# A change to a kernel

A Trainium2 kernel in raw Bass. Each change is traced through the code before it is run; then its result is given, and at the end why.

## The inputs

From the reference program:

~~~python
kernel_name = 'mk_sandwich_d1_jaxref_r4_d12b7d'
~~~

The reference program's inputs, by name, type and shape:

~~~text
L0_attn_query: float32 [8, 1024, 256]
L0_attn_mask: int32 [2, 512]
L0_attn_q_w: float32 [256, 256]
L0_attn_q_b: float32 [256]
L0_attn_k_w: float32 [256, 256]
L0_attn_k_b: float32 [256]
L0_attn_v_w: float32 [256, 256]
L0_attn_v_b: float32 [256]
L0_attn_out_w: float32 [256, 256]
L0_attn_out_b: float32 [256]
L0_ffn_gate_w: float32 [16, 256]
L0_ffn_w_gate: float32 [16, 256, 128]
L0_ffn_w_up: float32 [16, 256, 128]
L0_ffn_w_down: float32 [16, 128, 256]
L0_ffn_sw_gate: float32 [256, 128]
L0_ffn_sw_up: float32 [256, 128]
L0_ffn_sw_down: float32 [128, 256]
~~~

## The kernel

This version passes the check below. Parts that the changes do not touch are left out, as marked.

~~~python
import concourse.bass as bass
from concourse import mybir
from contextlib import ExitStack
BATCHES, SEQ, D = 8, 1024, 256
HEADS = 16
DH = D // HEADS
CH = 128
CHUNKS = SEQ // CH
HALF = SEQ // 2
HC = HALF // CH
KD = D // 128
QUADS = HEADS // 4
STEPS = 2 * QUADS
# ... lines 14 to 19 stand in the diff
GROUP = 512
GROUPS = TOKENS // GROUP
EPS = 1e-5
RSQRT_SEED = 0x5F3759DF
RECIP_SEED = 0x7EF311C7
F32 = mybir.dt.float32
F32R = mybir.dt.float32r
I32 = mybir.dt.int32
ALU = mybir.AluOpType
ACT = mybir.ActivationFunctionType
AX_X = mybir.AxisListType.X
PARTS = [(0, 0), (1, 0), (0, 1)]
JOBS = {
    23: ("XT", 1, 0, None), 24: ("XT", 1, 1, None), 27: ("XT", 1, 2, None), 28: ("XT", 1, 3, None),
}
for _s in range(STEPS):
    JOBS[8 * _s + 1] = ("SH", 0, _s + 1, None)
for _kind, _off, _i, _at in (
        ("OP", -1, 0, (5, 6, 7, 8)), ("OP", -1, 2, (15, 16, 20, 21)),
        ("QK", 1, 0, (29, 30, 31, 32, 35, 36, 37, 38)), ("V", 1, 0, (39, 40, 43, 44, 45, 46, 47, 48)),
        ("QK", 1, 4, (51, 52, 53, 54, 55, 56, 59, 60))):
    for _n, _u in enumerate(_at):
        JOBS[_u] = (_kind, _off, _i + _n // 2, _n % 2)
X_STATS = {0: 0, 2: 1, 5: 2, 6: 3, 7: 4, 8: 5, 9: 6, 10: 7}
A_STATS = {14: (0, 0), 15: (0, 1), 17: (0, 2), 20: (0, 3), 30: (1, 0), 32: (1, 1), 36: (1, 2), 38: (1, 3)}
SPLITS = {39: (0, 0, 0), 46: (0, 1, 0), 3: (-1, 0, 1), 11: (-1, 1, 1)}
RECIPS = {27: (0, 0, 0), 35: (0, 1, 0), 59: (0, 0, 1), 4: (-1, 1, 1)}
SEEDS = {16: "x", 21: "a0", 40: "a1"}
FIRST_JOBS = [("XT", i) for i in range(4)] + [("QK", i) for i in range(8)]
PER_BATCH = {"XT": 4, "QK": 8, "V": 4, "SH": 8, "OP": 4}
def skipped(job, first, last):
    kind, off, i, part = job
    return off == -1 and first or off == 1 and last or last and kind == "SH" and i == STEPS
def wait_apart(engine, semaphore, value, passed):
    engine.wait_ge(semaphore, value)
    engine.sem_inc(passed, 1)
def both_stages(nc, x, x1, wq, wk, wv, wo, biases, ob, ident_dram, out, comb_dram, gate_w, w_gate, w_up, w_down,
                sw_gate, sw_up, sw_down):
    xv = x.rearrange("(n p) d -> p n d", p=CH)
    x1v = x1.rearrange("(n p) d -> p n d", p=CH)
    outv = out.rearrange("(n p) d -> p n d", p=CH)
    GC = GROUP // CH
    WC = 3 * D
    ctx = ExitStack()
    with ctx:
        def sb(name, shape, dt=F32):
            return ctx.enter_context(nc.sbuf_tensor(name, shape, dt))
        def sem(name):
            return ctx.enter_context(nc.semaphore(name))
# ... lines 69 to 72 left out
        x_in = sb("x_in", [128, CHUNKS, D])
# ... lines 74 to 77 left out
        v_quad = [sb("v_quad0", [128, CHUNKS, 4 * VW])]
        qk_stack = [sb(f"qk_stack{q}", [128, 2, 2, SEQ], F32R) for q in range(QUADS - 1)]
        at2 = region()
        v_stage = sb("v_stage", [128, CHUNKS, HEADS, DH])
        v_quad += [sb(f"v_quad{q}", [128, CHUNKS, 4 * VW]) for q in range(1, QUADS)]
        probs_both = sb("probs", [128, 2, 4, HALF])
# ... lines 84 to 92 left out
        def projected(B, m):
            return first_parts if isinstance(B, int) and B == 0 and m == 1 else qk_parts
        def half_of(B, i, w):
            half, n = i // 2 % 2, i % 2
            return projected(B, i // 4)[:, 2 * n + w, half * HALF:(half + 1) * HALF]
        q_stack = [[qk_stack[q][:, p, 0, :] for p in range(2)] for q in range(QUADS)]
        k_stack = [[qk_stack[q][:, p, 1, :] for p in range(2)] for q in range(QUADS)]
        probs = [probs_both[:, i, :, :] for i in range(2)]
# ... lines 101 to 107 left out
        two = sb("two", [128, 1])
# ... lines 109 to 111 left out
        stats = sb("stats", [128, CHUNKS, 6])
        stats_a = [sb(f"stats_a{f}", [128, HC, 6]) for f in range(2)]
        scaled = x_res[:, 0:KD, :]
        mv_x = sb("mv_x", [128, CHUNKS, 2])
        mv_a = [sb(f"mv_a{f}", [128, HC, 2]) for f in range(2)]
        rstd_x = sb("rstd_x", [128, CHUNKS])
        rstd_a = [sb(f"rstd_a{f}", [128, HC]) for f in range(2)]
        newton = sb("newton", [128, CHUNKS])
        newton_a = [sb(f"newton_a{f}", [128, HC]) for f in range(2)]
        var_x = sb("var_x", [128, CHUNKS])
        var_a = [sb(f"var_a{f}", [128, HC]) for f in range(2)]
        w_raw = {n: probs[0][:, i, :].rearrange("p (k d) -> p k d", k=KD) for i, n in enumerate("qkvo")}
        with ExitStack() as banks:
            def pb(name, shape):
                return banks.enter_context(nc.psum_tensor(name, shape, F32))
            st_bank = [pb(f"st_bank{i}", [128, HALF]) for i in range(RING)]
            sm_bank = [pb(f"sm_bank{i}", [128, HALF]) for i in range(RING)]
            o_bank = pb("o_bank", [128, HALF])
            job_bank = pb("job_bank", [128, 512])
        with ExitStack() as banks:
            y_bank = banks.enter_context(nc.psum_tensor("y_bank", [128, GC, D], F32))
            u_last = banks.enter_context(nc.psum_tensor("u_bank1", [128, GROUP], F32))
            g_bank = [banks.enter_context(nc.psum_tensor(f"g_bank{i}", [128, GROUP], F32)) for i in range(2)]
            u_bank = [banks.enter_context(nc.psum_tensor("u_bank0", [128, GROUP], F32)), u_last]
        first_bank = [job_bank, o_bank]
        LATE = 4 * (UNITS * (BATCHES - 1) + 51)
        late_bank = [st_bank[(LATE + i) % RING] for i in range(RING)] + [sm_bank[i] for i in (1, 0, 2)]
        def bank_of(tile):
            return st_bank[tile % RING] if tile < LATE else late_bank[(tile - LATE) % 6]
        passed = {e: sem(f"passed_{e}") for e in ("dve", "pool", "sp")}
        const_loaded = sem("const_loaded")
        stacks_set = sem("stacks_set")
        bias_set = sem("bias_set")
        weights_split = sem("weights_split")
        x_loaded = sem("x_loaded")
        x_normed = sem("x_normed")
        mean_x_ready = sem("mean_x_ready")
        stats_x_done = sem("stats_x_done")
        stats_a_done = sem("stats_a_done")
        seed_chain = sem("seed_chain")
        rstd_chain = sem("rstd_chain")
        op_biased = sem("op_biased")
        mean_a_ready = sem("mean_a_ready")
        res_loaded = sem("res_loaded")
        x1_ready = sem("x1_ready")
        pool_chain = sem("pool_chain")
        x1_stored = sem("x1_stored")
        stack_loaded = [sem(f"stack_loaded{q}") for q in range(QUADS)]
        v_copied = sem("v_copied")
        st_ready = sem("st_ready")
        exp_done = sem("exp_done")
        pv_done = sem("pv_done")
        smax_ready = sem("smax_ready")
        smax_read = sem("smax_read")
        row_max_ready = sem("row_max_ready")
        gathered = sem("gathered")
        recip_begun = sem("recip_begun")
        recip_chain = sem("recip_chain")
        two_set = sem("two_set")
        divided = sem("divided")
        ctx_hi = sem("ctx_hi")
        ctx_split = sem("ctx_split")
        shift_loaded = sem("shift_loaded")
        o_stored = sem("o_stored")
        job_ready = {k: sem(f"{k}_ready") for k in PER_BATCH}
        job_read = {k: sem(f"{k}_read") for k in PER_BATCH}
        job_hi = {k: sem(f"{k}_hi") for k in ("XT", "QK")}
        seed_order = [("x", 0), ("x", 1)]
        for B in range(BATCHES):
            seed_order += ([("x", B + 2)] if B + 2 < BATCHES else []) + [("a0", B), ("a1", B)]
        def seed_no(chain, B):
            return seed_order.index((chain, B))
        def nth(kind, B, i):
            return B * PER_BATCH[kind] + (i + 1)
        GATHER_INC = 16 * 2 * 4
        def split_no(B, f, k):
            return 4 * B + 2 * k + f
        STACK_INC = 16 * (4 * 3 + 2)
        def over(place, used, name, shape, dt=F32):
            return nc.alloc_sbuf_tensor_at(name, shape, dt, offset=place + used)
        W_BYTES = 4 * ALL_E * WC
        w_exp = [over(at0, 0, "f_w_hi", [128, ALL_E, WC], F32R), over(at1, 0, "f_w_lo", [128, ALL_E, WC], F32R)]
        f_w_raw = over(at1, 0, "f_w_raw", [128, ALL_E, WC])
        logits, scores, rest, chosen = [over(at0, W_BYTES + 256 * i, n, [128, GC, EXPERTS])
                                        for i, n in enumerate(("logits", "scores", "rest", "chosen"))]
        comb = over(at1, W_BYTES, "comb", [128, GC, EXPERTS])
        top8 = over(at1, W_BYTES + 256, "top8", [128, GC, TOPK])
        total = over(at1, W_BYTES + 384, "total", [128, GC, 1])
        stats_y = over(at1, W_BYTES + 416, "stats_y", [128, GC, 6])
        mv_y = over(at1, W_BYTES + 512, "mv_y", [128, GC, 2])
        var_y, rstd_y, newton_y = [over(at1, W_BYTES + 544 + 32 * i, n, [128, GC])
                                   for i, n in enumerate(("var_y", "rstd_y", "newton_y"))]
        K = 1024
        fx_in = over(at2, 0, "f_x_in", [128, GC, D])
        x_sq = over(at2, 4 * K, "x_sq", [128, D])
        gate_raw = over(at2, 5 * K, "gate_raw", [EXPERTS, D])
        combT = over(at2, 6 * K, "combT", [EXPERTS, GROUP])
# ... lines 209 to 237 left out
        LAST = BATCHES - 1
# ... lines 239 to 243 left out
        def _(sp):
            sp.dma_start(x_in[:, :, :], xv[:, 0:CHUNKS, :]).then_inc(x_loaded, 16)
# ... lines 246 to 251 left out
            def load_x(B):
                wait_apart(sp, job_ready["XT"], nth("XT", B - 1, 3), passed["sp"])
                sp.dma_start(x_in[:, :, :], xv[:, bass.ds(B * CHUNKS, CHUNKS), :]).then_inc(x_loaded, 16)
            def load_stack(B, q, first):
                m = q // 2
                sp.wait_ge(job_read["QK"], nth("QK", B, 4 * m + 3))
                if not first:
                    sp.wait_ge(st_ready, 4 * (UNITS * (B - 1) + 16 * (q + 1)))
                for j in range(4):
                    h, p, base = 4 * q + j, j // 2, 64 * (j % 2)
                    src = slice(DH * (h % 8), DH * (h % 8) + DH)
                    for rows, pair in ((0, slice(0, 4, 2)), (16, slice(1, 3)), (48, slice(0, 4, 3))):
                        sp.dma_start(qk_stack[q][base + rows:base + rows + DH, p, :, :].bitcast(F32),
                                     projected(B, m)[src, pair, :].bitcast(F32)).then_inc(stack_loaded[q], 16)
# ... lines 266 to 268 left out
            def load_shift(B, s):
                q, f = (s // 2) % QUADS, s % 2
                sp.wait_ge(job_read["SH"], nth("SH", B, s))
                for j in range(4):
                    row = 64 * (j % 2) + 32
                    sp.dma_start(q_stack[q][j // 2][row:row + 1, f * HALF:(f + 1) * HALF].bitcast(F32),
                                 shift_row[f][HC * j:HC * (j + 1), :].bitcast(F32)).then_inc(shift_loaded, 16)
            def gather(B, s):
# ... lines 277 to 279 left out
                sp.wait_ge(o_stored, STEPS * B + s + 1)
# ... lines 281 to 284 left out
            def load_residual(B, f):
                wait_apart(sp, x1_stored, 16 * (2 * B + f + 1), passed["sp"])
                sp.dma_start(x_res[:, :, :], xv[:, bass.ds(B * CHUNKS + f * HC, HC), :]).then_inc(res_loaded, 16)
            def store_x1(B, f):
                wait_apart(sp, x1_ready, 2 * B + f + 2, passed["sp"])
                sp.dma_start(x1v[:, bass.ds(B * CHUNKS + f * HC, HC), :], x_res[:, :, :]).then_inc(x1_stored, 16)
# ... lines 291 to 297 left out
            def load_w(e):
                if e in (0, 6, 12):
                    sp.wait_ge(st_ready, 4 * (UNITS * LAST + 16 * (e // 6 + 1)))
                    sp.wait_ge(pv_done, UNITS * LAST + 16)
# ... lines 302 to 311 left out
            def f_load_x(g):
                sp.wait_ge(x1_stored, 16 * (g + 2))
                if g == 0:
                    sp.wait_ge(v_copied, QUADS * BATCHES)
# ... lines 316 to 319 left out
            def load_cb(g, e):
                if e == 0:
                    wait_apart(sp, E["comb_stored"], 16 * (g + 1), f_passed["sp"])
                    if g == 0:
                        sp.wait_ge(st_ready, 4 * UNITS * BATCHES)
                n = EXPERTS * g + e
                if not (isinstance(n, int) and n < 4):
# ... lines 327 to 329 left out
            def load_res(g):
                wait_apart(sp, E["out_stored"], 16 * (g + 1), f_passed["sp"])
                if g == 0:
                    sp.wait_ge(ctx_split, 4 * BATCHES)
# ... lines 334 to 378 left out
                    sp.wait_ge(E["xT_ready"], KD)
                    sp.wait_ge(E["sq_ready"], GC)
                    f_load_x(1)
                gather(b, 6)
                if not last:
                    load_shift(b, 8)
            for b in range(BATCHES):
                batch(b, b == 0, b == BATCHES - 1, b == BATCHES - 2)
            store_comb(0)
            for e in range(4):
                load_cb(0, e)
            gather(LAST, 7)
            load_residual(LAST, 0)
            def group(g, first, last):
                for e in range(EXPERTS):
                    if not (first and e < 4):
                        load_cb(g, e)
                    if g == 1 and e == 5:
                        store_x1(LAST, 0)
                        load_residual(LAST, 1)
                    if g == 1 and e == 11:
                        store_x1(LAST, 1)
                    if e == 1 and not first:
                        load_res(g - 1)
                    if e == 9 and not last:
                        wait_apart(sp, E["xT_ready"], KD * (g + 2), f_passed["sp"])
                        wait_apart(sp, E["sq_ready"], GC * (g + 2), f_passed["sp"])
                        if isinstance(g, int):
                            if g + 2 < GROUPS:
                                f_load_x(g + 2)
                        else:
                            f_load_x(g + 2)
                    if e == 12 and not first:
                        store_out(g - 1)
                if not last:
                    store_comb(g + 1)
            for g in range(GROUPS):
                group(g, g == 0, g == GROUPS - 1)
            load_res(GROUPS - 1)
            store_out(GROUPS - 1)
            sp.wait_ge(E["out_stored"], 16 * (GROUPS + 1))
        @block.tensor
# ... lines 421 to 430 stand in the diff
                    pe.wait_ge(smax_read, 4 * UNITS * BATCHES)
                elif tile >= RING:
                    pe.wait_ge(exp_done, tile - RING + 1)
# ... lines 434 to 458 stand in the diff
                        pe.wait_ge(*before.pop(0))
                    before.append((job_read[kind], nth(kind, B, i)))
                parts = (0, 1) if part is None else (part,)
                if kind == "XT":
                    half, k = i // 2, i % 2
                    pe.wait_ge(x_normed, B * CHUNKS + HC * (half + 1))
                    for c in range(HC):
                        last = nc.tensor.transpose(job_bank[:, c * CH:(c + 1) * CH],
                                                   x_in[:, half * HC + c, k * 128:(k + 1) * 128], ident[:, :])
                elif kind == "QK":
                    m, half, n = i // 4, i // 2 % 2, "qk"[i % 2]
                    if part != 1:
                        pe.wait_ge(job_read["XT"], nth("XT", B, 2 * half + 1))
                    for k in parts:
                        for t, (a, w) in enumerate(PARTS):
                            last = mm(job_bank[:, :], w_parts[n][w][:, k, m * 128:(m + 1) * 128],
                                      xT[a][:, k, half * HALF:(half + 1) * HALF],
                                      start=(k == 0 and t == 0), stop=(k == KD - 1 and t == len(PARTS) - 1))
                elif kind == "V":
                    if part != 1:
                        pe.wait_ge(job_read["XT"], nth("XT", B, 3))
                    steps = [(k, a, w) for k in range(KD) for a, w in PARTS]
                    for c in [2 * i + n for n in parts]:
                        for t, (k, a, w) in enumerate(steps):
                            last = mm(job_bank[:, (c % 2) * D:(c % 2 + 1) * D], xT[a][:, k, c * CH:(c + 1) * CH],
                                      w_parts["v"][w][:, k, :], start=(t == 0), stop=(t == len(steps) - 1))
                elif kind == "SH":
                    pe.wait_ge(row_max_ready, nth("SH", B, i))
                    last = nc.tensor.transpose(job_bank[0:4 * HC, 0:CH], row_max[:, :], ident[:, :])
                else:
                    f, h = i // 2, i % 2
                    if part != 1:
                        pe.wait_ge(ctx_split, split_no(B, f, 1) + 1)
                    steps = [(k, a, w) for k in range(KD) for a, w in PARTS]
                    for c in [2 * h + n for n in parts]:
                        for t, (k, a, w) in enumerate(steps):
                            last = mm(job_bank[:, (c % 2) * D:(c % 2 + 1) * D], cT[f][a][:, k, c * CH:(c + 1) * CH],
                                      w_parts["o"][w][:, k, :], start=(t == 0), stop=(t == len(steps) - 1))
                if part != 0:
                    last.then_inc(job_ready[kind], 1)
            READ = {"XT": "xT_read", "LG": "lg_read", "CB": "cbT_read", "GT": "gT_read"}
# ... lines 500 to 510 left out
            def lg(g, par):
                take_bank("LG", g, 0)
                pe.wait_ge(E["xT_read"], KD * (g + 1))
                if isinstance(g, int) and g == 0:
                    pe.wait_ge(E["gT_read"], KD)
                for c in range(GC):
                    at = c * 2 * EXPERTS
                    mm(job_bank[:, at:at + 2 * EXPERTS], fxT[par][0][:, 0, c * CH:(c + 1) * CH],
                       gT_both[:, 0, :], start=True, stop=False, skip_group_check=True)
                    for k in range(KD):
                        mm(job_bank[:, at:at + EXPERTS], fxT[par][1][:, k, c * CH:(c + 1) * CH],
                           gT[0][:, k, :], start=False, stop=False, skip_group_check=True)
                    last = mm(job_bank[:, at:at + 2 * EXPERTS], fxT[par][0][:, 1, c * CH:(c + 1) * CH],
# ... lines 524 to 531 left out
            def gu(g, par, e, first):
                n = ALL_E * g + e
                if first and e < EARLY:
                    pe.wait_ge(E["w_split"], e + 1)
                elif first:
                    pe.wait_ge(E["w_split_late"], e - EARLY + 1)
                if n == 0:
                    pe.wait_ge(exp_done, 4 * UNITS * BATCHES - 4)
                if n == 1:
                    pe.wait_ge(exp_done, 4 * UNITS * BATCHES)
                if e == 0:
                    pe.wait_ge(E["xT_read"], KD * (g + 1))
                if not (isinstance(n, int) and n < 2):
                    pe.wait_ge(E["gated_done"], n - 1)
                i = (e + par) % 2
                steps = [(k, a, b) for k in range(KD) for a, b in PARTS]
                for bank, col in ((g_bank[i], 0), (u_bank[i], D)):
                    for t, (k, a, b) in enumerate(steps):
                        last = mm(bank[:, :], w_exp[b][:, e, col + k * HID:col + (k + 1) * HID], fxT[par][a][:, k, :],
                                  start=(t == 0), stop=(t == len(steps) - 1))
                last.then_inc(E["gu_ready"], 1)
            def down(g, par, e):
                n = ALL_E * g + e
                pe.wait_ge(E["h_ready"], n + 1)
                if e == 0 and not (isinstance(g, int) and g == 0):
                    pe.wait_ge(E["y_stored"], 2 * g)
                i = (e + par) % 2
                for c in range(GC):
                    for t, (a, b) in enumerate(PARTS):
                        last = mm(y_bank[:, c, :], h[i][a][:, c * CH:(c + 1) * CH], w_exp[b][:, e, 2 * D:3 * D],
                                  start=(e == 0 and t == 0 and c % 2 == 0), stop=(e == ALL_E - 1 and t == 2),
                                  skip_group_check=True)
                last.then_inc(E["down_done"], 1)
            def gate_transposed(k):
                take_bank("GT", 0, k)
                pe.wait_ge(E["gate_ready"], 1)
                nc.tensor.transpose(job_bank[:, 0:EXPERTS], gate_raw[:, k * 128:(k + 1) * 128],
                                    ident[0:EXPERTS, 0:EXPERTS]).then_inc(E["gT_ready"], 1)
            pe.wait_ge(const_loaded, 16 * 8)
            for n, (kind, i) in enumerate(FIRST_JOBS):
                if (kind, i) == ("QK", 0):
                    pe.wait_ge(weights_split, 9)
                job(kind, 0, i, job_bank=first_bank[n % 2], banks=2)
            pe.wait_ge(job_read["QK"], nth("QK", 0, 7))
            before.clear()
# ... lines 577 to 590 stand in the diff
                    U, S = UNITS * b + u, STEPS * b + s
                    maxima = s + 2 < STEPS or not last
                    if kc == 0 and s % 2 == 0:
                        if maxima:
# ... lines 595 to 630 stand in the diff
                        if u in (50, 52):
                            xt(0, 0, (u - 50) // 2)
                        if u == 54:
                            lg(0, 0)
                        if u == 59:
                            cbt(0)
            for b in range(BATCHES):
                batch(b, b == 0, b == BATCHES - 1)
            gu(0, 0, 1, True)
            before_o = [(o_stored, STEPS * BATCHES)]
            def group(g, par, first, last):
                for e in range(ALL_E):
                    if e + 2 < ALL_E:
                        gu(g, par, e + 2, first)
                    elif not last:
                        gu(g + 1, 1 - par, e + 2 - ALL_E, False)
                    if not last and e in (4, 5):
                        xt(g + 1, 1 - par, e - 4)
                    if not last and e == 7:
                        lg(g + 1, 1 - par)
                    if not last and e == 12:
                        cbt(g + 1)
                    if first and e in (3, 6, 10, 11):
                        job("OP", LAST, {3: 0, 6: 1, 10: 2, 11: 3}[e], job_bank=o_bank, before=before_o)
                    down(g, par, e)
            for g in range(GROUPS):
                group(g, g % 2, g == 0, g == GROUPS - 1)
        @block.scalar
        def _(act):
            def job(kind, B, i, job_bank=job_bank):
                act.wait_ge(job_ready[kind], nth(kind, B, i))
                if kind == "XT":
                    half, k = i // 2, i % 2
                    if not (isinstance(B, int) and B == 0):
                        act.wait_ge(job_ready["V"], nth("V", B - 1, 3))
                    nc.scalar.activation(xT[0][:, k, half * HALF:(half + 1) * HALF], job_bank[:, :],
                                         ACT.Identity).then_inc(job_hi["XT"], 1)
                elif kind == "QK":
                    m, n = i // 4, i % 2
                    if B > 0 and i % 4 == 0:
                        for q in ((2, 3) if m == 0 else (0, 1)):
                            act.wait_ge(stack_loaded[q], STACK_INC * (B + m))
                    nc.scalar.activation(half_of(B, i, 0), job_bank[:, :],
                                         ACT.Identity, bias=bias[:, n, m:m + 1]).then_inc(job_hi["QK"], 1)
                elif kind == "V":
                    if i == 0 and not (isinstance(B, int) and B == 0):
# ... lines 677 to 680 left out
                elif kind == "OP":
# ... lines 682 to 693 left out
            def store_o(S):
                act.wait_ge(pv_done, CHUNKS * S)
                if S > 1:
                    act.wait_ge(gathered, GATHER_INC * (S - 1))
                nc.scalar.activation(o_sb[:, :], o_bank[:, :], ACT.Copy).then_inc(o_stored, 1)
# ... lines 699 to 705 left out
            def weight_hi(e):
                if e == 0:
                    for q in (2, 3):
                        act.wait_ge(stack_loaded[q], STACK_INC * BATCHES)
                act.wait_ge(w_loaded[e], 48)
                a_(w_exp[0][:, e, :], f_w_raw[:, e, :], ACT.Copy).then_inc(E["w_hi_ready"], 1)
            def xt_hi(g, par, k):
                act.wait_ge(E["xT_ready"], KD * g + k + 1)
                if not (isinstance(g, int) and g < 2):
                    act.wait_ge(E["gu_ready"], ALL_E * (g - 1))
                a_(fxT[par][0][:, k, :], job_bank[:, :], ACT.Identity).then_inc(E["xT_hi_ready"], 1)
            def squares(g, c):
                act.wait_ge(E["f_x_normed"], GC * (g + 1))
                if c == 0 and not (isinstance(g, int) and g == 0):
# ... lines 720 to 730 left out
                a_(lg_small[:, :, :], lg4(1), ACT.Copy).then_inc(E["lg_small_read"], 1)
            def tanh(g):
                act.wait_ge(E["lg_read"], g + 1)
                if not (isinstance(g, int) and g == 0):
                    act.wait_ge(E["route_chain"], ROUTE * g)
                a_(scores[:, :, :], logits[:, :, :], ACT.Tanh, scale=0.5).then_inc(E["tanh_ready"], 1)
            def silu(g, par, e):
                n = ALL_E * g + e
                act.wait_ge(E["gu_ready"], n + 1)
                if not (isinstance(n, int) and n < 2):
                    act.wait_ge(E["gated_done"], n - 1)
                i = (e + par) % 2
                a_(gate_act[i][:, :], g_bank[i][:, :], ACT.Silu).then_inc(E["silu_done"], 1)
            def h_hi(g, par, e):
                n = ALL_E * g + e
                if e < EXPERTS:
                    act.wait_ge(E["h_done"], EXPERTS * g + e + 1)
                else:
                    act.wait_ge(E["gated_done"], n + 1)
                if not (isinstance(n, int) and n < 2):
                    act.wait_ge(E["down_done"], n - 1)
                i = (e + par) % 2
                a_(h[i][0][:, :], h32[i][:, :], ACT.Copy).then_inc(E["h_hi_done"], 1)
            def store_y(g):
                act.wait_ge(E["down_done"], ALL_E * (g + 1))
                act.wait_ge(E["out_ready"], g + 1)
                for i in range(2):
                    a_(y[:, 2 * i:2 * i + 2, :], y_bank[:, 2 * i:2 * i + 2, :], ACT.Copy).then_inc(E["y_stored"], 1)
            def gate_squares():
                act.wait_ge(E["f_const_loaded"], 16)
                a_(x_sq[0:EXPERTS, :], gate_raw[:, :], ACT.Square, accum_out=gate_n[:, 0:1]).then_inc(E["gate_sq_ready"], 1)
            def gT_hi(k):
                act.wait_ge(E["gT_ready"], k + 1)
                a_(gT[0][:, k, :], job_bank[:, 0:EXPERTS], ACT.Identity).then_inc(E["gT_hi"], 1)
            def batch(b, first, last):
                for u in range(UNITS):
                    s, kc = u // CHUNKS, u % CHUNKS
                    U, S = UNITS * b + u, STEPS * b + s
                    for j in range(4):
                        act.wait_ge(st_ready, 4 * U + j + 1)
                        if j == 0 and U == 0:
                            act.wait_ge(stack_loaded[2], STACK_INC)
# ... lines 773 to 779 stand in the diff
                    if u - 1 in JOBS and not skipped(JOBS[u - 1], first, last):
                        kind, off, i, part = JOBS[u - 1]
                        if kind in ("XT", "QK", "V", "OP") and part != 0:
                            job(kind, b + off, i)
                    if u in SPLITS and not (first and SPLITS[u][0]):
                        off, f, k = SPLITS[u]
                        split_hi(b + off, f, k)
                    if last:
                        if u in (21, 23, 25, 27, 29, 31):
                            weight_hi((u - 21) // 2)
                        if u in (37, 38, 40, 41, 42, 43):
                            weight_hi({37: 6, 38: 7, 40: 8, 41: 9, 42: 10, 43: 11}[u])
                        if u == 8:
                            gate_squares()
                        if u in (32, 33, 34, 35):
                            squares(0, u - 32)
                        if u in (46, 48):
                            gT_hi((u - 46) // 2)
                        if u in (51, 53):
                            xt_hi(0, 0, (u - 51) // 2)
                        if u == 55:
                            small_logits(0)
                        if u == 56:
                            tanh(0)
            for b in range(BATCHES):
                batch(b, b == 0, b == BATCHES - 1)
            store_o(STEPS * BATCHES)
            def group(g, par, first, last):
                for e in range(ALL_E):
                    silu(g, par, e)
                    if e == 1 and not first:
                        store_y(g - 1)
                    if first and 1 <= e <= ALL_E - EARLY:
                        weight_hi(EARLY + e - 1)
                    if first and e in (3, 9):
                        split_hi(LAST, e // 9, 1)
                    if first and e in (5, 8, 12, 13):
                        job("OP", LAST, {5: 0, 8: 1, 12: 2, 13: 3}[e], o_bank)
                    if not last:
                        if e in (5, 6):
                            squares(g + 1, 2 * (e - 5))
                            squares(g + 1, 2 * (e - 5) + 1)
                        if e in (6, 7):
                            xt_hi(g + 1, 1 - par, e - 6)
                        if e == 9:
                            small_logits(g + 1)
                        if e == 11:
                            tanh(g + 1)
                    h_hi(g, par, e)
            for g in range(GROUPS):
                group(g, g % 2, g == 0, g == GROUPS - 1)
            store_y(GROUPS - 1)
        @block.vector
        def _(dve):
            v = nc.vector
            def ln_x_stats(B, c):
                if c == 0:
                    dve.wait_ge(x_loaded, 16 * (B + 1))
                    if B > 0:
                        dve.wait_ge(x_normed, CHUNKS * B)
                v.bn_stats(stats[:, c, :], x_in[:, c, :]).then_inc(stats_x_done, 1)
            def ln_x_aggr(B, c):
                wait_apart(dve, stats_x_done, CHUNKS * B + c + 1, passed["dve"])
                v.bn_aggr(mv_x[:, c, :], stats[:, c, :]).then_inc(mean_x_ready, 1)
            def ln_a_stats(B, f, c):
                wait_apart(dve, op_biased, PER_BATCH["OP"] * B + 2 * f + c // 2 + 1, passed["dve"])
                if B > 0 and c == 0:
                    dve.wait_ge(x1_ready, 2 * B + f)
                v.bn_stats(stats_a[f][:, c, :], attn_out[f][:, c, :]).then_inc(stats_a_done, 1)
            def ln_a_aggr(B, f, c):
                wait_apart(dve, stats_a_done, HC * (2 * B + f) + c + 1, passed["dve"])
                v.bn_aggr(mv_a[f][:, c, :], stats_a[f][:, c, :]).then_inc(mean_a_ready, 1)
            def seed(n, var, mv, dst):
                v.tensor_scalar(var, mv, EPS, None, ALU.add).then_inc(seed_chain, 1)
                dve.wait_ge(seed_chain, 3 * n + 1)
                v.tensor_scalar(dst.bitcast(I32), var.bitcast(I32), 1, None,
                                ALU.logical_shift_right).then_inc(seed_chain, 1)
                dve.wait_ge(seed_chain, 3 * n + 2)
                v.tensor_scalar(dst.bitcast(I32), dst.bitcast(I32), -1, RSQRT_SEED, ALU.mult,
                                ALU.add).then_inc(seed_chain, 1)
            def seed_x(B):
                dve.wait_ge(mean_x_ready, CHUNKS * (B + 1))
                seed(seed_no("x", B), var_x[:, :], mv_x[:, :, 1], rstd_x[:, :])
# ... lines 863 to 873 stand in the diff
            def combine_maxima(S, f):
                dve.wait_ge(smax_read, 32 * (S + 1))
                if not (isinstance(S, int) and S == 0):
                    dve.wait_ge(job_ready["SH"], S)
                v.tensor_tensor(row_max[:, :], score_max[f][:, :, 0], score_max[f][:, :, 1],
                                ALU.max).then_inc(row_max_ready, 1)
            def job(kind, B, i, job_bank=job_bank):
                if kind in ("XT", "QK"):
                    dve.wait_ge(job_hi[kind], nth(kind, B, i))
                    if kind == "XT":
                        half, k = i // 2, i % 2
                        at = (slice(None), k, slice(half * HALF, (half + 1) * HALF))
                        v.tensor_tensor(xT[1][at], job_bank[:, :], xT[0][at].bitcast(F32),
                                        ALU.subtract).then_inc(job_read[kind], 1)
                    else:
                        m, n = i // 4, i % 2
                        v.scalar_tensor_tensor(half_of(B, i, 1), job_bank[:, :], bias[:, n, m:m + 1],
                                               half_of(B, i, 0).bitcast(F32), ALU.add,
                                               ALU.subtract).then_inc(job_read[kind], 1)
                    return
                if kind in ("V", "OP"):
                    return
                dve.wait_ge(job_ready[kind], nth(kind, B, i))
                if kind == "SH":
                    f = i % 2
                    S = STEPS * B + i
                    if not (isinstance(S, int) and S < 2):
                        dve.wait_ge(shift_loaded, 64 * (S - 1))
                    v.tensor_scalar(shift_row[f][:, :], job_bank[0:4 * HC, 0:CH], -1.0, None,
                                    ALU.mult).then_inc(job_read["SH"], 1)
            def sum_recip(B, f, k):
                dve.wait_ge(gathered, GATHER_INC * (STEPS * B + 4 * k + 2 + f + 1))
                n = split_no(B, f, k)
                if n:
                    dve.wait_ge(divided, n)
                v.tensor_scalar(recip[:, :].bitcast(I32), sum_part[f][:, :].bitcast(I32), -1, RECIP_SEED,
                                ALU.mult, ALU.add).then_inc(recip_begun, 1)
            def split_lo(B, f, k):
                dve.wait_ge(ctx_hi, split_no(B, f, k) + 1)
                v.scalar_tensor_tensor(cT[f][1][:, k, :], o_part[f][:, :], bias[:, 2, k:k + 1],
                                       cT[f][0][:, k, :].bitcast(F32), ALU.add, ALU.subtract).then_inc(ctx_split, 1)
            def weight_lo(e):
# ... lines 916 to 918 left out
            def rsqrt_step(n, dst, var_, source, guard, tmp, chain, base):
                if not (isinstance(base, int) and base + n == 0):
# ... lines 921 to 923 left out
                elif n == 1:
                    ins = v.tensor_scalar(dst.bitcast(I32), var_.bitcast(I32), 1, None, ALU.logical_shift_right)
                elif n == 2:
                    ins = v.tensor_scalar(dst.bitcast(I32), dst.bitcast(I32), -1, RSQRT_SEED, ALU.mult, ALU.add)
                elif n % 3 == 0:
                    ins = v.scalar_tensor_tensor(tmp, dst, -0.5, dst, ALU.mult, ALU.mult)
                elif n % 3 == 1:
# ... lines 931 to 948 left out
            def norm_step(g, n):
                if n == 0:
                    dve.wait_ge(E["sq_ready"], GC * (g + 1))
                    if not (isinstance(g, int) and g == 0):
# ... lines 953 to 969 left out
            def route_step(g, n):
# ... lines 971 to 975 left out
                if n == 0:
                    ins = v.tensor_scalar(scores[:, :, :], scores[:, :, :], 0.5, 0.5, ALU.mult, ALU.add)
                elif n <= 4:
                    ins = v.max(out=top8[:, n - 1, :], in_=scores[:, n - 1, :])
                elif n <= 8:
                    ins = v.match_replace(out=rest[:, n - 5, :], in_to_replace=top8[:, n - 5, :],
                                          in_values=scores[:, n - 5, :], imm_value=0.0)
                elif n == 9:
                    ins = v.tensor_tensor(chosen[:, :, :], scores[:, :, :], rest[:, :, :], ALU.subtract)
                elif n == 10:
                    ins = v.reduce_sum(total[:, :, 0], chosen[:, :, :], AX_X)
                elif n == 11:
                    ins = v.reciprocal(total[:, :, :], total[:, :, :])
                elif n == 12:
                    if not (isinstance(g, int) and g == 0):
# ... lines 991 to 994 left out
            def cbt_copy(g):
                dve.wait_ge(E["cbT_ready"], g + 1)
                if not (isinstance(g, int) and g == 0):
                    dve.wait_ge(E["comb_stored"], 16 * g)
                v.tensor_copy(combT[:, :], job_bank[0:EXPERTS, :]).then_inc(E["cbT_read"], 1)
            def gate(g, par, e):
# ... lines 1001 to 1003 left out
                if not (isinstance(n, int) and n < 2):
# ... lines 1005 to 1043 left out
            def group_0(u):
# ... lines 1045 to 1064 left out
                if u == 57:
                    dve.wait_ge(st_ready, 4 * (UNITS * LAST + 48))
# ... lines 1067 to 1073 left out
            for c in range(CHUNKS):
                ln_x_stats(0, c)
            for c in range(CHUNKS):
# ... lines 1077 to 1093 left out
            for S in range(2):
                for kc in range(CHUNKS):
                    reduce(S, S, kc, 0)
                    reduce(S, S, kc, 1)
                if S == 0:
                    combine_maxima(0, 0)
                    job("SH", 0, 0)
            def batch(b, first, last):
                for u in range(UNITS):
                    s, kc = u // CHUNKS, u % CHUNKS
                    S = STEPS * b + s
                    maxima = s + 2 < STEPS or not last
                    if kc == 0 and not (last and s == STEPS - 1):
                        combine_maxima(S + 1, (s + 1) % 2)
# ... lines 1108 to 1111 left out
                    if maxima:
                        reduce(S + 2, (s + 2) % STEPS, kc, 0)
# ... lines 1114 to 1123 left out
                    if u in SEEDS:
# ... lines 1125 to 1127 left out
                        elif not first:
                            seed_a(b - 1, int(SEEDS[u][1]))
                    if maxima:
                        reduce(S + 2, (s + 2) % STEPS, kc, 1)
# ... lines 1132 to 1137 left out
            for b in range(BATCHES):
                batch(b, b == 0, b == BATCHES - 1)
# ... lines 1140 to 1192 left out
        def _(pool):
            g = nc.gpsimd
            def set_stacks(q):
                g.memset(v_quad[q][:, :, :], 1.0).then_inc(stacks_set, 1)
# ... lines 1197 to 1212 left out
            def norm_x(B):
                rsqrt(seed_no("x", B), rstd_x[:, :], var_x[:, :], newton[:, :])
                for c in range(CHUNKS):
# ... lines 1216 to 1236 left out
            def copy_v(B, q, first):
                wait_apart(pool, job_read["V"], nth("V", B, 3), passed["pool"])
                if not first:
                    wait_apart(pool, pv_done, UNITS * (B - 1) + 16 * (q + 1), passed["pool"])
                g.tensor_copy(v_quad[q][:, :, :].rearrange("p c (h w) -> p c h w", h=4)[:, :, :, 0:DH],
# ... lines 1242 to 1308 left out
            for b in range(BATCHES):
                batch(b, b == 0, b == BATCHES - 1)
            pool.sem_inc(E["out_ready"], 1)
            def group(g, first, last):
# ... lines 1313 to 1319 left out
                elif g == 1:
# ... lines 1321 to 1333 left out
def kernel(**inputs):
# ... lines 1335 to 1357 left out
    return r.results[0]["out"].reshape(BATCHES, SEQ, D)
~~~

## The check

Each version is built for the chip and then run in the instruction-level simulator with its race detector on. The run must end, and the outputs must be finite and agree with the reference within bounds. A version can fail by a data race, a semaphore race, a deadlock, NaN or inf, wrong values, a read of memory that it has not written, or a refusal by the build. The simulator fills memory that was never written with NaN and refuses most reads of bytes that still belong to an earlier tile.

## Change 1, to the kernel above

~~~diff
--- before.py
+++ after.py
@@ -14,6 +14,8 @@
 UNITS = STEPS * CHUNKS
 RING = 3
 VW = 2 * DH
+HEAD_AT = (0, 2, 1, 3)
+MAX_AT = ((0, 1), (1, 1), (0, 0), (1, 0))
 EXPERTS, HID, TOPK = 16, 128, 8
 ALL_E = EXPERTS + 1
 TOKENS = BATCHES * SEQ
@@ -421,10 +423,15 @@
         def _(pe):
             mm = nc.tensor.matmul
             before = []
-            def st(U, s, kc, j, new_step):
-                q, f, p, e, tile = s // 2, s % 2, j // 2, j % 2, 4 * U + j
-                if new_step is not None:
-                    pe.wait_ge(shift_loaded, 64 * (new_step + 1))
+            def st(tile):
+                U, i = tile // 4, tile % 4
+                if U >= UNITS * BATCHES:
+                    return
+                S, kc, j = U // CHUNKS, U % CHUNKS, HEAD_AT[i]
+                s = S % STEPS
+                q, f, p, e = s // 2, s % 2, j // 2, j % 2
+                if kc == 0 and i == 0:
+                    pe.wait_ge(shift_loaded, 64 * (S + 1))
                 if tile >= LATE + 6:
                     pe.wait_ge(exp_done, tile - 6 + 1)
                 elif tile >= LATE + RING:
@@ -434,25 +441,27 @@
                 rows = slice(64 * e, 64 * e + 64)
                 mm(bank_of(tile)[:, :], k_stack[q][p][rows, kc * CH:(kc + 1) * CH],
                    q_stack[q][p][rows, f * HALF:(f + 1) * HALF], start=True, stop=True).then_inc(st_ready, 1)
-            def smax(S, s, kc, half, e):
+            def smax(S, s, kc, i):
                 q, f = s // 2, s % 2
                 p, c = kc // HC, kc % HC
+                half, e = MAX_AT[i]
                 tok = f * HALF + c * CH
-                n = 32 * S + 4 * kc + 2 * half + e
+                n = 32 * S + 4 * kc + i
                 if n >= RING:
                     pe.wait_ge(smax_read, n - RING + 1)
                 rows = slice(64 * e, 64 * e + 64)
                 mm(sm_bank[n % RING][:, :], q_stack[q][p][rows, tok:tok + CH],
                    k_stack[q][p][rows, half * HALF:(half + 1) * HALF], start=True, stop=True).then_inc(smax_ready, 1)
-            def pv(U, S, s, kc):
+            def pv(S, s, kc, e):
                 q = s // 2
-                if kc == 0 and not (isinstance(S, int) and S == 0):
+                if e == 0 and kc == 0 and S > 0:
                     pe.wait_ge(o_stored, S)
-                pe.wait_ge(exp_done, 4 * U + 4)
+                rows = slice(64 * e, 64 * e + 64)
                 for j in range(4):
-                    last = mm(o_bank[32 * j:32 * j + 32, :], v_quad[q][:, kc, VW * j:VW * j + 32],
-                              probs[0 if kc % 2 == 0 else 1][:, j, :], start=(kc == 0), stop=(kc == CHUNKS - 1))
-                last.then_inc(pv_done, 1)
+                    last = mm(o_bank[32 * j:32 * j + 32, :], v_quad[q][rows, kc, VW * j:VW * j + 32],
+                              probs[kc % 2][rows, j, :], start=(kc == 0 and e == 0), stop=(kc == CHUNKS - 1 and e == 1))
+                if e == 1:
+                    last.then_inc(pv_done, 1)
             def job(kind, B, i, part=None, job_bank=job_bank, banks=1, before=before):
                 if part != 1:
                     if len(before) == banks:
@@ -577,14 +586,14 @@
             pe.wait_ge(stack_loaded[0], STACK_INC)
             for S in range(2):
                 for n in range(4 * CHUNKS):
-                    smax(S, S, n // 4, n // 2 % 2, n % 2)
+                    smax(S, S, n // 4, n % 4)
                 if S == 0:
                     job("SH", 0, 0)
             for i in range(4):
                 job("V", 0, i, job_bank=first_bank[(i + 1) % 2], banks=2)
             before.pop(0)
-            for j in range(RING):
-                st(0, 0, 0, j, 0)
+            for tile in range(6):
+                st(tile)
             def batch(b, first, last):
                 for u in range(UNITS):
                     s, kc = u // CHUNKS, u % CHUNKS
@@ -595,36 +604,25 @@
                             B2 = b if s < 6 else b + 1
                             pe.wait_ge(stack_loaded[(s // 2 + 1) % QUADS], STACK_INC * (B2 + 1))
                         pe.wait_ge(v_copied, QUADS * b + s // 2 + 1)
-                    def maximum(half, e):
+                    def maximum(i):
                         if maxima:
-                            smax(S + 2, (s + 2) % STEPS, kc, half, e)
-                    def scores(j):
-                        if u + 1 < UNITS:
-                            st(U + 1, (u + 1) // CHUNKS, (u + 1) % CHUNKS, j, S + 1 if kc == CHUNKS - 1 else None)
-                        elif not last:
-                            st(U + 1, 0, 0, j, S + 1)
-                    if u == 0 and first:
-                        st(U, s, kc, 3, None)
-                    late = last and u >= 50
-                    scores(0)
-                    scores(1)
-                    if late:
-                        scores(2)
-                        scores(3)
-                    maximum(0, 0)
+                            smax(S + 2, (s + 2) % STEPS, kc, i)
                     if last and u == UNITS - 1:
                         gu(0, 0, 0, True)
-                    pv(U, S, s, kc)
-                    maximum(0, 1)
-                    if not late:
-                        scores(2)
-                    maximum(1, 0)
-                    if not late:
-                        scores(3)
+                    pe.wait_ge(exp_done, 4 * U + 4)
+                    st(4 * U + 6)
+                    pv(S, s, kc, 0)
+                    maximum(0)
+                    st(4 * U + 7)
+                    maximum(1)
+                    st(4 * U + 8)
+                    pv(S, s, kc, 1)
+                    maximum(2)
+                    st(4 * U + 9)
                     if u in JOBS and not skipped(JOBS[u], first, last):
                         kind, off, i, part = JOBS[u]
                         job(kind, b + off, i, part)
-                    maximum(1, 1)
+                    maximum(3)
                     if last:
                         if u in (45, 47):
                             gate_transposed((u - 45) // 2)
@@ -773,7 +771,7 @@
                             act.wait_ge(stack_loaded[3], STACK_INC)
                         if j == 0 and U >= 2:
                             act.wait_ge(pv_done, U - 1)
-                        nc.scalar.activation(probs[kc % 2][:, j, :], bank_of(4 * U + j)[:, :],
+                        nc.scalar.activation(probs[kc % 2][:, HEAD_AT[j], :], bank_of(4 * U + j)[:, :],
                                              ACT.Exp).then_inc(exp_done, 1)
                     if kc == 0 and not (first and s == 0):
                         store_o(S)
@@ -863,11 +861,12 @@
             def seed_a(B, f):
                 dve.wait_ge(mean_a_ready, HC * (2 * B + f + 1))
                 seed(seed_no(f"a{f}", B), var_a[f][:, :], mv_a[f][:, :, 1], rstd_a[f][:, :])
-            def reduce(S, s, kc, half):
+            def reduce(S, s, kc, pair):
                 f = s % 2
                 p, c = kc // HC, kc % HC
-                for e in range(2):
-                    n = 32 * S + 4 * kc + 2 * half + e
+                for i in (2 * pair, 2 * pair + 1):
+                    half, e = MAX_AT[i]
+                    n = 32 * S + 4 * kc + i
                     dve.wait_ge(smax_ready, n + 1)
                     v.reduce_max(score_max[f][:, HC * (2 * p + e) + c, half:half + 1], sm_bank[n % RING][:, :],
                                  AX_X).then_inc(smax_read, 1)
~~~

### Trace

1. The hunks, in order.
 - Constants: `HEAD_AT` (position to head) and `MAX_AT` (position to key half and row group).
 - `st(tile)`: derives U, S, kc and head from the tile number; touches `shift_loaded`, `exp_done`, `st_ready`, the score banks and the stacks.
 - `smax`: `half, e` come from `MAX_AT[i]`; `smax_read`, `smax_ready`, `sm_bank`.
 - `pv`: split into contraction rows 0-63 and 64-127, accumulating in `o_bank`; `pv_done` only on e = 1.
 - Preamble: six score tiles instead of three plus one.
 - Batch loop: new order, lead of six tiles, explicit `exp_done` wait.
 - ScalarE: `probs` slot is `HEAD_AT[j]`.
 - VectorE `reduce`: follows `MAX_AT`.

2. Heads. Are the exponentials stored under the right head? Tile 4U+1 has `j = HEAD_AT[1]` = 2, so p=1, e=0. ScalarE writes `probs[kc % 2][:, HEAD_AT[j], :]`, slot 2. `pv` multiplies slot 2 by V columns of head 2. The four positions form a permutation and close.

3. Maxima. Position 0 is half 0, e=1; position 3 is half 1, e=0. PE and VectorE both use `n = 32 * S + 4 * kc + i`, bank n%3 and the same `MAX_AT`. Destination `HC * (2 * p + e) + c`, column `half`, is written once per combination. Ring reuse waits `smax_read` n-2, matching the n-3 reader. No wrong maximum.

4. Score coverage. The preamble issues 0..5. Unit U issues 4U+6..4U+9: U=0 gives 6..9, U=1 gives 10..13. At U=510 the calls are 2046, 2047, 2048, 2049; the last two return because 2048//4 = 512. No tile is skipped or repeated. The old separate tile 3 is included in the preamble.

5. Can the longer lead deadlock? Preamble tile 5 waits `exp_done` 3, satisfied by tiles 0..2, already issued. The stack waits on ScalarE at U=0 depend on QK jobs already read. In unit U, tile 4U+9 waits `exp_done` 4U+7, thus exponential 4U+6, issued just above. ScalarE unit U+1 waits `pv_done` U, which needs only units through U-1. `store_o(S)` waits 8S products, also earlier units. PE then waits `o_stored` S at the first product. These edges form no cycle.

6. Does the earlier shift wait close a cycle? Step S+1's first tile is now called at kc=6. For step 1 that is u=6, tile 32, waiting `shift_loaded` 128. Its SH job is at u=1. For step 5 the call is u=38, while SH is u=33; the QK job finishing at u=38 comes after, so it matters that SP does not queue its stack load ahead of that shift. Those SP lines are partly left out; the visible tail does `gather(b, 6)` then `load_shift(b, 8)`, whose inputs arise around u=56 and 57, before u=62. No printed cycle appears.

7. Stack lifetime. The new quad is waited at even s, kc=0, two steps before its scores. Reload waits `st_ready` at 4*(64(B-1)+16(q+1)), still exactly the tiles of that quad because tiles remain monotone. `load_w` uses the same count. Both close.

8. Late banks. LATE is 4*(448+51)=1996. Tile 1996 is issued at u=49; 1999 at u=50 waits all 2048 maxima reads before using `sm_bank[1]`. From 2002 the wait is on tile-6. The final four tiles use st, st, st and `sm_bank[1]`. `gu(0,0,0)` waits 2044 exponentials, releasing the other two sm banks; `gu(0,0,1)` waits all. This closes by `pe.wait_ge(exp_done, 4 * UNITS * BATCHES)`.

9. `probs` lifetime. Unit U+1 writes the opposite buffer; unit U+2 waits `pv_done` U+1. `last.then_inc(pv_done, 1)` is now on e=1, after both halves. MATMULs complete in program order by the Trainium skill's TensorE page, so this increment covers e=0 reads too.

10. Operands of `pv`. V is [64,32], probs [64,512], both starting at partition 0 or 64; output starts at 0, 32, 64 or 96 and is 512 fp32. These are allowed start positions and one bank. `v_quad` and `probs` are whole-partition writes, so both halves are initialised.

11. Accumulation flags. At kc=0 only e=0 has start, clearing its own bank and quadrant; e=1 adds. The four j outputs lie in separate quadrants. Seven further chunks add, and stop is on the final e=1. As arithmetic this equals the old 128-row product.

12. Does anything order the two row tiles on `o_bank`? e=0 head 0 writes quadrant 0 from array rows 0-63; e=1 head 0 writes the same bank and quadrant from rows 64-127. The old `pv` used all 128 rows, so this conflict is new. The Trainium skill's PSUM page says that different row tiles may not access one PSUM bank at the same time, that software must synchronise them, and that overlap raises `PSUM_COLLISION`.

13. In U=0 the instructions between are `maximum(0)`, `st(7)`, `maximum(1)`, `st(8)`. Their waits are `smax_read` and `exp_done` for other producers; none waits for the e=0 product. The intervening e=1 matmuls occupy rows 64-127 and delay the second half in practice, so collision there is less sure.

14. At U=511 that spacing vanishes. `maxima` is false, and `st(2051)` and `st(2052)` both return at `if U >= UNITS * BATCHES`. The code issues four e=0 products and immediately four e=1 products. There is no semaphore between them. The TensorE page says tiles in distinct row groups run concurrently, with starts about 4 ns apart, while a 512-column stream lasts hundreds of ns. Ordered completion does not prevent overlapping writes, so head 0's two writes can be active together in quadrant 0.

15. The reverse boundary, e=1 of U to e=0 of U+1, also has no wait on `pv_done`; `exp_done` 4U+8 does not prove that e=1 finished. At most units it has e=0 work between and is weaker than U=511.

16. The mappings, counts, bank aliases and printed dependencies close. The remaining fault is the unsynchronised accumulation from two row tiles into `o_bank`, clearest at U=511. Whether the check reports this TensorE-to-TensorE conflict is the main uncertainty; the forecast is a PSUM conflict.

Verdict before the run: it fails with a data race (chance of passing: 46 in 100).

### Result

The version failed with a data race.

~~~text
PsumBankConflict: PSUM bank conflict (core 0): PE WRITE(o_bank) and the earlier PE WRITE(o_bank) both use PSUM bank 6, partitions 0-31, and nothing orders them: the earlier instruction is PE instruction #185 and engine PE is only synchronized with PE instructions through #183. PSUM collision: two Tensor Engine matmuls from different row tiles (stationary operands at SBUF partitions 0 and 64, tiling mode 64x32) write the same PSUM bank quadrant (partitions 0-31 and 0-31) without ordering. The PE array runs different row tiles of one tiling mode concurrently; on trn2 this is NRT error 1004 (PSUM_COLLISION) at 4 or more fp32 columns per matmul and silently wrong sums at 1-2 columns.
Prior Instruction I-3036 :  PE Matmult out=[dt.float32@o_bank_set:[[512, 32], [1, 512]]] in=[dt.float32@probs_set:[[4096, 64], [1, 512]], dt.float32@v_quad0_set:[[1024, 64], [1, 32]]] start_tensor_calc=True stop_tensor_calc=False tile_size=(64, 32) tile_position=(0, 0) 
Current Instruction I-3048 :  PE Matmult out=[dt.float32@o_bank_set:[[512, 32], [1, 512]]] in=[dt.float32@probs_set+262144:[[4096, 64], [1, 512]], dt.float32@v_quad0_set+65536:[[1024, 64], [1, 32]]] start_tensor_calc=False stop_tensor_calc=False tile_size=(64, 32) tile_position=(64, 0) 
~~~

## Trying a fix

Steps 12 to 15 found this: prior I-3036 (PE #185) is `pv` with e=0, current I-3048 is e=1, rows 0 and 64, quadrant 0 of `o_bank`. Completion waits at both boundaries of the halves order them and keep the row split.

~~~diff
--- before.py
+++ after.py
@@ -164,4 +164,5 @@
         exp_done = sem("exp_done")
         pv_done = sem("pv_done")
+        pv_half = sem("pv_half")
         smax_ready = sem("smax_ready")
         smax_read = sem("smax_read")
@@ -457,10 +458,14 @@
                 if e == 0 and kc == 0 and S > 0:
                     pe.wait_ge(o_stored, S)
+                U = CHUNKS * S + kc
+                if e == 1:
+                    pe.wait_ge(pv_half, U + 1)
+                elif U > 0:
+                    pe.wait_ge(pv_done, U)
                 rows = slice(64 * e, 64 * e + 64)
                 for j in range(4):
                     last = mm(o_bank[32 * j:32 * j + 32, :], v_quad[q][rows, kc, VW * j:VW * j + 32],
                               probs[kc % 2][rows, j, :], start=(kc == 0 and e == 0), stop=(kc == CHUNKS - 1 and e == 1))
-                if e == 1:
-                    last.then_inc(pv_done, 1)
+                last.then_inc(pv_done if e == 1 else pv_half, 1)
             def job(kind, B, i, part=None, job_bank=job_bank, banks=1, before=before):
                 if part != 1:
~~~

Each half now starts after the other half's last matmul completed, and matmuls complete in order, so all four heads are covered. Both waits count increments of earlier PE instructions, so no cycle arises, and `pv_done` keeps its counts for the other engines. One semaphore is added, whose total with the left-out ones is not visible. A fault hidden behind this early stop, such as SP's order around the longer score lead, is the larger risk. Chance of passing: 82 in 100.

The patched version passed the check.

The run bears out that the unordered row tiles were the fault, and the patch cures it; the patched version was not run on a chip. The `pv_done` wait was not tested alone. At the first unit of a later step it repeats what `pe.wait_ge(o_stored, S)` already orders. The row split and the mappings stay, but neither half, nor any PE instruction after it, can overlap the half before the wait.

## Why change 1 failed

The Trainium skill's PSUM page gives the rule: different row tiles may not access one PSUM bank at the same time, and software must synchronise them. Before the change each product contracted all 128 rows in one matmul, so no two row tiles accumulated in `o_bank`.

A chip is exposed too: the page measured error 1004 at 4 or more columns, and these writes have 512. The overlap timing in this kernel was not run.

The trace in hindsight. Step 12 decided it, with the missing wait found in step 13. Step 13 then calls the collision in unit 0 "less sure" because intervening matmuls delay the second half; that was a guess about timing, and the check needs an ordering wait. Its "intervening e=1 matmuls" fits only three of the four listed: `st(8)` has `HEAD_AT[0]` = 0, so e=0.

The report comes far earlier than the U=511 that steps 14 and 16 single out. By the printed code 184 PE matmuls and transposes precede the first product: 16 XT, 48 QK, 64 maxima, 1 SH, 48 V, six preamble tiles and `st(6)`. The product for head 0 with e=0 in unit 0 is thus likely the message's #185. The result settles step 16's doubt whether such a pair is reported.

The message does not name step 15's boundary; the patched version closes it with the `pv_done` wait. Step 15 is too broad where unit U+1 begins a step: there `pe.wait_ge(o_stored, S)` already orders the boundary, because `store_o` waits for `pv_done` at `CHUNKS * S`. It holds for the units inside a step. Step 6 rested partly on left-out SP lines.

To carry over. When a full-height matmul is split into row tiles of one tiling mode that write one PSUM bank quadrant, look for a semaphore wait or an explicit drain between the halves and back to the next first half; for the check, issue order and matmuls placed between them do not supply it.
